# Two-layer dense GNN with residual add and layer normalization, blockwise

A Trainium2 kernel in raw Bass, and a series of changes to it. Each change is traced through the code, then its result is given.

The kernel computes both adjacency products in transposed form, with sixteen column blocks of 512 rows and a four-slot ring of adjacency chunks. The sync engine loads each chunk, ScalarE rounds it to `a_hi`, VectorE forms the remainder `a_lo`, and TensorE adds three products per tile into the PSUM sums `one`, `two` and `again`. Eight phases of two rows sum layer 1 and reuse or reload chunks for those layer 2 blocks whose `z` is known, parking partial sums in `side`; 22 closing windows add the last two blocks, apply the ReLU, add `x` on GpSimd, transpose, normalize and store. Counting semaphores order every hand-over between engines, with thresholds that are constants or come from a block, row, chunk or window number.

## The reference

~~~python
import numpy as np
import jax
import jax.numpy as jnp
def _softmax(x, axis=-1):
    return jax.nn.softmax(x, axis=axis)
def _gelu(x):
    return jax.nn.gelu(x, approximate=True)
def _silu(x):
    return jax.nn.silu(x)
def _sigmoid(x):
    return jax.nn.sigmoid(x)
def _layernorm(x, axis=-1, eps=1e-05):
    m = jnp.mean(x, axis=axis, keepdims=True)
    v = jnp.var(x, axis=axis, keepdims=True)
    return (x - m) / jnp.sqrt(v + eps)
def _scatter_add(tgt, idx, src, axis=0):
    return tgt.at[idx].add(src)
def _segment_sum(src, seg, n):
    return jax.ops.segment_sum(src, seg, n)
kernel_name = 'mk_adj_resnorm_d1_adj_r2_3fdbcf'
def setup_inputs(seed: int=0):
    np.random.seed(seed)
    _w = jnp.asarray
    def _rec_inputs():
        import jax
        import jax.numpy as jnp
        _gk = jax.random.key(seed)
        x = -0.000929 + 1 * jax.random.normal(jax.random.fold_in(_gk, 1), (8192, 128), jnp.float32)
        _a = jax.random.bernoulli(jax.random.fold_in(_gk, 2), 0.000976562, (8192, 8192))
        _a = jnp.logical_or(_a, jnp.eye(8192, dtype=bool))
        _af = _a.astype(jnp.float32)
        _af = _af * jax.random.uniform(jax.random.fold_in(_gk, 3), (8192, 8192), jnp.float32, 0.05, 1)
        adj = _af
        return (x, adj)
    x, adj = _rec_inputs()
    def _L0_gnn_setup():
        import jax, jax.numpy as jnp
        import numpy as np
        N = 4096
        D = 128
        key = jax.random.key(seed)
        kx, ka, kw1, kw2 = jax.random.split(key, 4)
        x = jax.random.normal(kx, (N, D), dtype=jnp.float32)
        A = jax.random.uniform(ka, (N, N), dtype=jnp.float32)
        s = 0.05
        W1 = jax.random.normal(kw1, (D, D), dtype=jnp.float32) * s
        b1 = jnp.zeros((D,), dtype=jnp.float32)
        W2 = jax.random.normal(kw2, (D, D), dtype=jnp.float32) * s
        b2 = jnp.zeros((D,), dtype=jnp.float32)
        return {'x': x, 'A': A, 'W1': W1, 'b1': b1, 'W2': W2, 'b2': b2}
    _L0_gnn_all = _L0_gnn_setup()
    _L0_gnn_in = {k: v for k, v in _L0_gnn_all.items() if k in ('W1', 'b1', 'W2', 'b2')}
    del _L0_gnn_all
    return {'x': x, 'adj': adj, 'L0_gnn_W1': _L0_gnn_in['W1'], 'L0_gnn_b1': _L0_gnn_in['b1'], 'L0_gnn_W2': _L0_gnn_in['W2'], 'L0_gnn_b2': _L0_gnn_in['b2']}
def reference(x, adj, L0_gnn_W1, L0_gnn_b1, L0_gnn_W2, L0_gnn_b2):
    import jax
    import jax.numpy as jnp
    def _L0_gnn_ref(x, A, W1, b1, W2, b2):
        import jax, jax.numpy as jnp
        import numpy as np
        N = 4096
        D = 128
        h = jax.nn.relu(jnp.matmul(A, jnp.matmul(x, W1)) + b1)
        h = jax.nn.relu(jnp.matmul(A, jnp.matmul(h, W2)) + b2)
        return h
    x = _layernorm(x + _L0_gnn_ref(x, adj, L0_gnn_W1, L0_gnn_b1, L0_gnn_W2, L0_gnn_b2), axis=-1)
    return x
_drawn_inputs = setup_inputs
def setup_inputs(seed=0):
    import zlib
    import numpy as np
    out = dict(_drawn_inputs(seed))
    spreads = {'L0_gnn_b1': (0.0, 0.1), 'L0_gnn_b2': (0.0, 0.1)}
    factors = {}
    for name, (base, spread) in spreads.items():
        noise = np.random.default_rng([zlib.crc32(name.encode()), seed]).standard_normal(out[name].shape)
        drawn = base * np.exp(spread * noise) if base else spread * noise
        out[name] = jnp.asarray(drawn.astype(out[name].dtype))
    for name, factor in factors.items():
        out[name] = (out[name] * factor).astype(out[name].dtype)
    return out
~~~

## The kernel

This version passes the check below.

~~~python
from contextlib import ExitStack
import concourse.bass as bass
from concourse import mybir
ALU = mybir.AluOpType
ACT = mybir.ActivationFunctionType
F32 = mybir.dt.float32
F32R = mybir.dt.float32r
P = 128
D = 128
BLOCK = 512
TILES = BLOCK // P
HALF = 2
CHUNKS = TILES // HALF
RING = 4
GROUP = 2
LAGS = 6
EPS = 1e-5
LAYER1, FUSED, AGAIN = "layer1", "fused", "again"
def row_plan(phase, blocks):
    known = GROUP * phase
    single = [(LAYER1, None, kb) for kb in range(known, blocks)]
    again = [(AGAIN, q, kb) for q in range(phase) for kb in range(known - GROUP, known)]
    fused = [(FUSED, None, kb) for kb in range(known)]
    begin = single[:-2][:2]
    light = begin + again + single[len(begin):-2]
    plan, used = [], 0
    for n, block in enumerate(light):
        plan.append(block)
        while used < len(fused) * (n + 1) // len(light):
            plan.append(fused[used])
            used += 1
    return plan + single[-2:]
class Row:
    def __init__(self, phase, blocks):
        self.phase, self.start = phase, GROUP * phase
        self.chunks = [(kind, q, kb, half) for kind, q, kb in row_plan(phase, blocks) for half in range(CHUNKS)]
        self.first, self.last = {}, {}
        for n, (kind, q, _, _) in enumerate(self.chunks):
            sums = {LAYER1: ["one"], FUSED: ["one", "two"], AGAIN: [q]}[kind]
            for s in sums:
                self.first.setdefault(s, n)
                self.last[s] = n
        self.leaving = sorted((s for s in self.last if s != "one"), key=lambda s: self.last[s])
        assert all(self.last[s] + RING < len(self.chunks) for s in self.leaving)
        assert len(self.chunks) % RING == 0
    def leaving_before(self, n):
        return [s for s in self.leaving if self.last[s] + RING == n]
    def row_of(self, q, r):
        return r + (GROUP * q - self.start)
def gnn_kernel(nc, a_t, x_t, w1, b1, w2, b2, ident, out):
    blocks = x_t.shape[1] // BLOCK
    phases = blocks // GROUP
    rows = [Row(p, blocks) for p in range(phases)]
    per_row = [len(r.chunks) for r in rows]
    in_dram = blocks * CHUNKS
    begins = [GROUP * sum(per_row[:p]) for p in range(phases + 1)]
    leaves = [GROUP * sum(len(r.leaving) for r in rows[:p]) for p in range(phases + 1)]
    closing = [(kb, half) for kb in range(blocks - GROUP, blocks) for half in range(CHUNKS)]
    assert len(closing) == RING and blocks % 2 == 0
    with ExitStack() as ctx:
        def sb(name, shape, dt=F32):
            return ctx.enter_context(nc.sbuf_tensor(name, shape, dt))
        def psum(name, shape):
            return ctx.enter_context(nc.psum_tensor(name, shape, F32))
        def sem(name):
            return ctx.enter_context(nc.semaphore(name))
        y_hi = sb("y_hi", [P, blocks, BLOCK], F32R)
        y_lo = sb("y_lo", [P, blocks, BLOCK], F32R)
        z_hi = sb("z_hi", [P, blocks, BLOCK], F32R)
        z_lo = sb("z_lo", [P, blocks, BLOCK], F32R)
        a_raw = sb("a_raw", [P, RING, HALF * BLOCK])
        a_hi = sb("a_hi", [P, RING, HALF * BLOCK], F32R)
        a_lo = sb("a_lo", [P, RING, HALF * BLOCK], F32R)
        side = sb("side", [P, blocks, BLOCK])
        row_t = sb("row_t", [P, 2, BLOCK])
        x_again = sb("x_again", [P, 2, BLOCK])
        result = sb("result", [P, 2, BLOCK])
        w1_sb = sb("w1_sb", [P, D])
        w2_sb = sb("w2_sb", [P, D])
        id_sb = sb("id_sb", [P, P])
        bias = sb("bias", [P, 2])
        stats = sb("stats", [P, TILES, 6])
        mean_var = sb("mean_var", [P, TILES, 2])
        eps = sb("eps", [P, 1])
        deviation = sb("deviation", [P, TILES])
        guess = sb("guess", [P, TILES])
        newton = sb("newton", [P, TILES])
        inverse = sb("inverse", [P, TILES])
        shift = sb("shift", [P, TILES])
        one = psum("one", [P, 2, BLOCK])
        two = psum("two", [P, BLOCK])
        again = psum("again", [P, 2, BLOCK])
        small = psum("small", [P, 2, BLOCK])
        w1_in, weights_in, eps_set = sem("w1_in"), sem("weights_in"), sem("eps_set")
        x_in = [sem(f"x_in{g}") for g in range(blocks)]
        a_in = [sem(f"a_in{s}") for s in range(RING)]
        a_hi_made = sem("a_hi_made")
        a_lo_made = sem("a_lo_made")
        a_used = sem("a_used")
        y_summed, y_hi_made, y_lo_made = sem("y_summed"), sem("y_hi_made"), sem("y_lo_made")
        h1_made = sem("h1_made")
        z_summed, z_hi_made, z_lo_made = sem("z_summed"), sem("z_hi_made"), sem("z_lo_made")
        two_left = sem("two_left")
        h2_summed, h2_made = sem("h2_summed"), sem("h2_made")
        x_again_in = [sem(f"x_again_in{s}") for s in range(2)]
        residual_made, turned, measured = sem("residual_made"), sem("turned"), sem("measured")
        variance_made, rooted, inverted = sem("variance_made"), sem("rooted"), sem("inverted")
        shift_made, result_made = sem("shift_made"), sem("result_made")
        stored = [sem(f"stored{s}") for s in range(2)]
        def turns(eng, turn):
            for p, row in enumerate(rows):
                if p == 0:
                    for r in range(GROUP):
                        turn(row, r * per_row[p], r, r > 0)
                    continue
                with eng.Fori(0, GROUP) as j:
                    turn(row, j * per_row[p] + begins[p], j + row.start, True)
        def windows(eng, window):
            def at(w):
                window(w, w % 2, lambda lag: 0 <= w - lag < blocks)
            for w in range(LAGS):
                at(w)
            with eng.Fori(LAGS // 2, blocks // 2) as i:
                for parity in range(2):
                    window(i * 2 + parity, parity, lambda lag: True)
            for w in range(blocks, blocks + LAGS):
                at(w)
        def closing_base(w):
            return w * len(closing) + begins[phases]
        block = ctx.enter_context(nc.Block())
        @block.sync
        def _(sp):
            def load(n, base, chunk, first=False):
                if not first:
                    sp.wait_ge(a_lo_made, base + (n - RING + 1))
                sp.dma_start(a_raw[:, n % RING, :], a_t[chunk, :, :]).then_inc(a_in[n % RING], 16)
            def load_x(kb):
                sp.dma_start(side[:, kb, :], x_t[:, kb * BLOCK:(kb + 1) * BLOCK]).then_inc(x_in[kb], 16)
            def turn(row, base, r, later):
                if not later:
                    sp.dma_start(w1_sb[:, :], w1).then_inc(w1_in, 16)
                    load_x(0)
                    load_x(1)
                for n, (kind, q, kb, half) in enumerate(row.chunks):
                    of = row.row_of(q, r) if kind == AGAIN else r
                    load(n, base, of * in_dram + (CHUNKS * kb + half), not later and n < RING)
                    if not later and n == 0:
                        sp.dma_start(w2_sb[:, :], w2).then_inc(weights_in, 16)
                        sp.dma_start(bias[:, 0:1], b1).then_inc(weights_in, 16)
                        sp.dma_start(bias[:, 1:2], b2).then_inc(weights_in, 16)
                        sp.dma_start(id_sb[:, :], ident).then_inc(weights_in, 16)
                    if not later and half == 0 and kb + 2 < blocks:
                        load_x(kb + 2)
            turns(sp, turn)
            def window(w, parity, has):
                for n, (kb, half) in enumerate(closing):
                    if has(0):
                        load(n, closing_base(w), w * in_dram + (CHUNKS * kb + half))
                    if n == 3 and has(5):
                        sp.wait_ge(result_made, w - 4)
                        sp.dma_start(out[w - 5, :, :], result[:, 1 - parity, :]).then_inc(stored[1 - parity], 16)
                    if n == 3 and has(2):
                        if has(4):
                            sp.wait_ge(residual_made, w - 3)
                        sp.dma_start(x_again[:, parity, :], x_t[:, bass.ds((w - 2) * BLOCK, BLOCK)])\
                            .then_inc(x_again_in[parity], 16)
            windows(sp, window)
            for parity in range(2):
                sp.wait_ge(stored[parity], 16 * (blocks // 2))
        @block.scalar
        def _(act):
            def round_chunk(n, base, first=False):
                act.wait_ge(a_in[n % RING], base * (16 // RING) + 16 * (n // RING + 1))
                if not first:
                    act.wait_ge(a_used, base + (n - RING + 1))
                nc.scalar.copy(a_hi[:, n % RING, :], a_raw[:, n % RING, :]).then_inc(a_hi_made, 1)
            def round_y(kb):
                act.wait_ge(y_summed, kb + 1)
                nc.scalar.copy(y_hi[:, kb, :], small[:, kb % 2, :]).then_inc(y_hi_made, 1)
            def round_z(r):
                act.wait_ge(z_summed, r + 1)
                nc.scalar.copy(z_hi[:, bass.ds(r, 1), :], small[:, 0:1, :]).then_inc(z_hi_made, 1)
            def relu_h2(r):
                act.wait_ge(h2_summed, r + 1)
                h2_t = side[:, bass.ds(r, 1), :]
                nc.scalar.activation(h2_t, h2_t, ACT.Relu, bias=bias[:, 1:2]).then_inc(h2_made, 1)
            nc.scalar.preload_act_table(ACT.Sqrt)
            def turn(row, base, r, later):
                for n in range(len(row.chunks)):
                    if later and n == 6:
                        round_z(r - 1)
                    if not later and n < 2:
                        round_y(n)
                    if not later and n >= 5 and n % 2 == 1:
                        round_y(n // 2)
                    round_chunk(n, base, not later and n < RING)
            turns(act, turn)
            def window(w, parity, has):
                for n in range(len(closing)):
                    if n == 0 and has(1) and not has(2):
                        round_z(blocks - 1)
                    if n == 1 and has(0) and has(2) or n == 0 and not has(0) and has(1):
                        relu_h2(w - 2)
                    if n == 2 and has(4):
                        act.wait_ge(shift_made, w - 3)
                        if has(6):
                            act.wait_ge(stored[parity], w * 8 - (32 + 8 * parity))
                    if n >= 2 and has(4):
                        for t in range(TILES // 2 * (n - 2), TILES // 2 * (n - 1)):
                            cols = slice(t * D, (t + 1) * D)
                            scaled = nc.scalar.activation(result[:, parity, cols], one[:, parity, cols], ACT.Identity,
                                                          scale=inverse[:, t:t + 1], bias=shift[:, t:t + 1])
                        if n == 3:
                            scaled.then_inc(result_made, 1)
                    if n == 3 and not has(0) and has(1):
                        relu_h2(w - 1)
                    if n == 3 and has(3):
                        if not has(4):
                            act.wait_ge(eps_set, 1)
                        act.wait_ge(variance_made, w - 2)
                        nc.scalar.activation(deviation[:, :], mean_var[:, :, 1], ACT.Sqrt, bias=eps[:, 0:1])\
                            .then_inc(rooted, 1)
                    if has(0):
                        round_chunk(n, closing_base(w))
            windows(act, window)
        @block.vector
        def _(dve):
            def rest_of_chunk(n, base):
                dve.wait_ge(a_hi_made, base + (n + 1))
                nc.vector.tensor_tensor(a_lo[:, n % RING, :], a_raw[:, n % RING, :], a_hi[:, n % RING, :],
                                        ALU.subtract).then_inc(a_lo_made, 1)
            def rest_of_y(kb):
                dve.wait_ge(y_hi_made, kb + 1)
                nc.vector.tensor_tensor(y_lo[:, kb, :], small[:, kb % 2, :], y_hi[:, kb, :],
                                        ALU.subtract).then_inc(y_lo_made, 1)
            def rest_of_z(r):
                dve.wait_ge(z_hi_made, r + 1)
                nc.vector.tensor_tensor(z_lo[:, bass.ds(r, 1), :], small[:, 0:1, :], z_hi[:, bass.ds(r, 1), :],
                                        ALU.subtract).then_inc(z_lo_made, 1)
            def make_h1(r, chunks, parity):
                dve.wait_ge(weights_in, 64)
                dve.wait_ge(a_used, chunks)
                nc.vector.tensor_scalar(row_t[:, 0, :], one[:, parity, :], bias[:, 0:1], 0.0, ALU.add, ALU.max)\
                    .then_inc(h1_made, 1)
            def take_out(s, row, base, r):
                dve.wait_ge(a_used, base + (row.last[s] + 1))
                of = r if s == "two" else row.row_of(s, r)
                total = side[:, bass.ds(of, 1), :]
                part = two[:, None, :] if s == "two" else again[:, s % 2:s % 2 + 1, :]
                if s == "two" or row.phase == 1:
                    nc.vector.tensor_copy(total, part).then_inc(two_left, 1)
                else:
                    nc.vector.tensor_tensor(total, part, total, ALU.add).then_inc(two_left, 1)
            nc.vector.memset(eps[:, :], EPS).then_inc(eps_set, 1)
            dve.wait_ge(eps_set, 1)
            nc.vector.memset(shift[:, :], 0.0).then_inc(two_left, 1)
            def turn(row, base, r, later):
                for n in range(len(row.chunks)):
                    if later and n == 3:
                        make_h1(r - 1, base, bass.ds((r - 1) % 2, 1))
                    if later and n == 6:
                        rest_of_z(r - 1)
                    if not later and n < 2:
                        rest_of_y(n)
                    if not later and n >= 5 and n % 2 == 1:
                        rest_of_y(n // 2)
                    for s in row.leaving_before(n):
                        take_out(s, row, base, r)
                    rest_of_chunk(n, base)
            turns(dve, turn)
            def window(w, parity, has):
                for n in range(len(closing)):
                    if n == 3 and has(0) and not has(1):
                        make_h1(blocks - 1, begins[phases], slice((blocks - 1) % 2, (blocks - 1) % 2 + 1))
                    if n == 0 and has(1) and not has(2):
                        rest_of_z(blocks - 1)
                    if n == 0 and has(4):
                        dve.wait_ge(rooted, w - 3)
                        if has(5):
                            dve.wait_ge(result_made, w - 4)
                        nc.vector.reciprocal(guess[:, :], deviation[:, :]).then_inc(inverted, 1)
                        dve.wait_ge(inverted, w * 4 - 15)
                        nc.vector.scalar_tensor_tensor(out=newton[:, :], in0=mean_var[:, :, 1], scalar=EPS,
                                                       in1=guess[:, :], op0=ALU.add, op1=ALU.mult)\
                            .then_inc(inverted, 1)
                        dve.wait_ge(inverted, w * 4 - 14)
                        nc.vector.scalar_tensor_tensor(out=newton[:, :], in0=newton[:, :], scalar=-0.5,
                                                       in1=guess[:, :], op0=ALU.mult, op1=ALU.mult)\
                            .then_inc(inverted, 1)
                        dve.wait_ge(inverted, w * 4 - 13)
                        nc.vector.scalar_tensor_tensor(out=inverse[:, :], in0=newton[:, :], scalar=1.5,
                                                       in1=guess[:, :], op0=ALU.add, op1=ALU.mult)\
                            .then_inc(inverted, 1)
                        dve.wait_ge(inverted, w * 4 - 12)
                        nc.vector.scalar_tensor_tensor(out=shift[:, :], in0=mean_var[:, :, 0], scalar=-1.0,
                                                       in1=inverse[:, :], op0=ALU.mult, op1=ALU.mult)\
                            .then_inc(shift_made, 1)
                    if n == 1 and has(3):
                        dve.wait_ge(turned, w - 2)
                        for t in range(TILES):
                            last = nc.vector.bn_stats(stats[:, t, :], one[:, 1 - parity, t * D:(t + 1) * D])
                        last.then_inc(measured, 1)
                        dve.wait_ge(measured, w - 2)
                    if n == (3 if has(0) else 0) and has(1):
                        dve.wait_ge(a_used, closing_base(w))
                        total = side[:, bass.ds(w - 1, 1), :]
                        nc.vector.tensor_tensor(total, again[:, 1 - parity:2 - parity, :], total, ALU.add)\
                            .then_inc(h2_summed, 1)
                    if has(0):
                        rest_of_chunk(n, closing_base(w))
                    if n == 1 and has(3):
                        for t in range(TILES):
                            last = nc.vector.bn_aggr(mean_var[:, t, :], stats[:, t, :])
                        last.then_inc(variance_made, 1)
            windows(dve, window)
        @block.gpsimd
        def _(pool):
            pool.wait_ge(z_summed, blocks)
            pool.wait_ge(weights_in, 64)
            def add_x(r, parity, first=False):
                if not first:
                    pool.wait_ge(turned, r - 1)
                pool.wait_ge(h2_made, r + 1)
                pool.wait_ge(x_again_in[parity], r * 8 + (16 - 8 * parity))
                nc.gpsimd.tensor_tensor(row_t[:, parity:parity + 1, :], side[:, bass.ds(r, 1), :],
                                        x_again[:, parity:parity + 1, :], ALU.add).then_inc(residual_made, 1)
            add_x(0, 0, True)
            add_x(1, 1, True)
            with pool.Fori(1, blocks // 2) as i:
                for parity in range(2):
                    add_x(i * 2 + parity, parity)
        @block.tensor
        def _(pe):
            def sum_chunk(n, base, targets, half, kb):
                slot = n % RING
                pe.wait_ge(a_lo_made, base + (n + 1))
                for t in range(HALF):
                    k = (HALF * half + t) * P
                    i = slice(t * BLOCK, (t + 1) * BLOCK)
                    for total, hi, lo, begins_here, ends_here in targets:
                        nc.tensor.matmul(total, lo[:, kb, k:k + P], a_hi[:, slot, i],
                                         start=begins_here and t == 0, stop=False)
                        nc.tensor.matmul(total, hi[:, kb, k:k + P], a_hi[:, slot, i], start=False, stop=False)
                        last = nc.tensor.matmul(total, hi[:, kb, k:k + P], a_lo[:, slot, i], start=False,
                                                stop=ends_here and t == HALF - 1)
                last.then_inc(a_used, 1)
            def sum_y(kb):
                pe.wait_ge(x_in[kb], 16)
                for t in range(TILES):
                    last = nc.tensor.matmul(small[:, kb % 2, t * D:(t + 1) * D], side[:, kb, t * P:(t + 1) * P],
                                            w1_sb[:, :], start=True, stop=True)
                last.then_inc(y_summed, 1)
            def sum_z(r):
                pe.wait_ge(weights_in, 64)
                pe.wait_ge(h1_made, r + 1)
                for t in range(TILES):
                    last = nc.tensor.matmul(small[:, 0, t * D:(t + 1) * D], row_t[:, 0, t * P:(t + 1) * P],
                                            w2_sb[:, :], start=True, stop=True)
                last.then_inc(z_summed, 1)
            def turn(row, base, r, later):
                if not later:
                    pe.wait_ge(w1_in, 16)
                    sum_y(0)
                    sum_y(1)
                left = (r - row.start) * len(row.leaving) + (leaves[row.phase] + 1)
                parity = r % 2 if row.phase == 0 else pe.snap(r % 2)
                for n, (kind, q, kb, half) in enumerate(row.chunks):
                    targets = []
                    if kind in (LAYER1, FUSED):
                        if not later and half == 0:
                            pe.wait_ge(y_lo_made, kb + 1)
                        targets.append((one[:, bass.ds(parity, 1), :], y_hi, y_lo,
                                        n == row.first["one"], n == row.last["one"]))
                    if kind == FUSED:
                        if n == row.first["two"]:
                            pe.wait_ge(two_left, left)
                        targets.append((two[:, :], z_hi, z_lo, n == row.first["two"], n == row.last["two"]))
                    if kind == AGAIN:
                        if n == row.first[q]:
                            pe.wait_ge(two_left, left + (row.leaving.index(q - 2) + 1 if q >= 2 else 0))
                        targets.append((again[:, q % 2, :], z_hi, z_lo, n == row.first[q], n == row.last[q]))
                    if kind in (FUSED, AGAIN) and half == 0:
                        pe.wait_ge(z_lo_made, kb + 1)
                    sum_chunk(n, base, targets, half, kb)
                    if later and n == 1:
                        sum_z(r - 1)
                    if not later and half == CHUNKS - 1 and kb + 2 < blocks:
                        sum_y(kb + 2)
            turns(pe, turn)
            def window(w, parity, has):
                for n, (kb, half) in enumerate(closing):
                    if has(0):
                        if n == 0 and has(2):
                            pe.wait_ge(h2_summed, w - 1)
                        elif n == 0:
                            pe.wait_ge(two_left, leaves[phases] + 1)
                        if kb == blocks - 1 and half == 0 and not has(1):
                            pe.wait_ge(z_lo_made, blocks)
                        sum_chunk(n, closing_base(w), [(again[:, parity, :], z_hi, z_lo, n == 0, n == RING - 1)],
                                  half, kb)
                        if n == 1 and not has(1):
                            sum_z(blocks - 1)
                    if n == 3 and has(2):
                        pe.wait_ge(residual_made, w - 1)
                        if has(4):
                            pe.wait_ge(result_made, w - 3)
                        for t in range(TILES):
                            last = nc.tensor.transpose(one[:, parity, t * D:(t + 1) * D],
                                                       row_t[:, parity, t * P:(t + 1) * P], id_sb[:, :])
                        last.then_inc(turned, 1)
            windows(pe, window)
def kernel(x, adj, L0_gnn_W1, L0_gnn_b1, L0_gnn_W2, L0_gnn_b2):
    import numpy as np
    import concourse.bacc as bacc
    from concourse.bass_utils import run_bass_kernel_spmd
    n = adj.shape[0]
    blocks = n // BLOCK
    a_t = np.asarray(adj).reshape(blocks, BLOCK, blocks, CHUNKS, HALF, P).transpose(0, 2, 3, 5, 4, 1)
    arrays = {
        "a_t": np.ascontiguousarray(a_t).reshape(blocks * blocks * CHUNKS, P, HALF * BLOCK),
        "x_t": np.ascontiguousarray(np.asarray(x).T),
        "w1": np.asarray(L0_gnn_W1),
        "b1": np.asarray(L0_gnn_b1).reshape(D, 1),
        "w2": np.asarray(L0_gnn_W2),
        "b2": np.asarray(L0_gnn_b2).reshape(D, 1),
        "ident": np.eye(P, dtype=np.float32),
    }
    nc = bacc.Bacc("TRN2", target_bir_lowering=False, num_devices=1, dynamic_dma_scratch_size=2048)
    ins = [nc.dram_tensor(name, a.shape, F32, kind="ExternalInput").ap() for name, a in arrays.items()]
    out = nc.dram_tensor("out", (blocks, P, BLOCK), F32, kind="ExternalOutput").ap()
    gnn_kernel(nc, *ins, out)
    result = run_bass_kernel_spmd(nc, [arrays], core_ids=[0]).results[0]["out"]
    return np.asarray(result).reshape(blocks, P, TILES, D).transpose(0, 2, 1, 3).reshape(n, D)
~~~

## The check

Each version is built for the chip and then run in the instruction-level simulator with its race detector on. The run must end, and the outputs must be finite and agree with the reference within bounds. A version can fail by a data race (a PSUM bank conflict among them), a semaphore race, a deadlock, NaN or inf, wrong values, a read of memory that it has not written, or a refusal by the build. The simulator fills memory that was never written with NaN and refuses most reads of bytes that still belong to an earlier tile.

## Change 1, to the kernel above

~~~diff
--- before.py
+++ after.py
@@ -14,15 +14,19 @@
 RING = 4
 GROUP = 2
 LAGS = 6
+ALIGN = 32
+EARLY = 4
 EPS = 1e-5
 LAYER1, FUSED, AGAIN = "layer1", "fused", "again"
 def row_plan(phase, blocks):
     known = GROUP * phase
-    single = [(LAYER1, None, kb) for kb in range(known, blocks)]
+    own, ahead = list(range(known, known + GROUP)), list(range(known + GROUP, blocks))
+    single = [(LAYER1, None, kb) for kb in (ahead[:-1] + own + ahead[-1:] if phase else own + ahead)]
     again = [(AGAIN, q, kb) for q in range(phase) for kb in range(known - GROUP, known)]
     fused = [(FUSED, None, kb) for kb in range(known)]
     begin = single[:-2][:2]
     light = begin + again + single[len(begin):-2]
+    paired = len(light) - (EARLY if GROUP * (phase + 1) == blocks else 0)
     plan, used = [], 0
     for n, block in enumerate(light):
         plan.append(block)
~~~

The change reorders the LAYER1 blocks in `row_plan` for phases 1 to 6, and adds the constants `ALIGN` and `EARLY` and a local `paired`. Two things are to be checked: whether `single` still holds each `kb` from `known` upward exactly once, also when `ahead` is empty, and whether `Row`'s `first`, `last` and `leaving` positions and the `z_lo_made` waits suit the resulting plan.

Phase 0 takes `own + ahead`, which is 0 to 15 ascending, the order in which the first row waits with `pe.wait_ge(y_lo_made, kb + 1)` and calls `sum_y(kb + 2)`. Phase 1 has `own` = 2, 3 and `ahead` = 4 to 15, so `single` is 4 to 14, then 2, 3, then 15: fourteen blocks, each once. In phase 7 `ahead` is empty, both of its slices are empty, and `own` = 14, 15 remains. Each `kb` from `known` upward stands once in `single`.

`Row` fills `first` and `last` from `kind` and `q`, and list lengths alone decide where blocks fall. In phase 1 the AGAIN blocks hold chunks 4 to 7 and `two` runs from chunk 14 to 31; 31 + 4 = 35 is below 36, so the assert holds; the lengths, and with them the positions, are unchanged in every phase. Row 2 waits for `z_lo_made` of 2 at chunk 6, after `sum_z(1)` at chunk 1, while VectorE runs `rest_of_z` before its own chunk 6. The moved LAYER1 blocks read `y_hi` and `y_lo`, for which TensorE already waited up to 16 in row 0. The reordered sums are therefore complete and ordered.

Verdict: it passes the check.

Result: the version passed the check.

## Change 2, to the kernel above

~~~diff
--- before.py
+++ after.py
@@ -140,7 +140,6 @@
                 if not later:
                     sp.dma_start(w1_sb[:, :], w1).then_inc(w1_in, 16)
                     load_x(0)
-                    load_x(1)
                 for n, (kind, q, kb, half) in enumerate(row.chunks):
                     of = row.row_of(q, r) if kind == AGAIN else r
                     load(n, base, of * in_dram + (CHUNKS * kb + half), not later and n < RING)
~~~

The change removes the `load_x(1)` call that preceded the chunk loop of the first row on the sync engine. Two things are to be checked: whether the remaining `load_x` calls increment every `x_in[kb]` on which `sum_y` waits, and whether each block of `side` is written before `sum_y` reads it.

On the sync engine the first row now issues `load_x(0)`, and then `load_x(kb + 2)` at each `half == 0` with `kb` from 0 to 13. The indices are 0 and 2 to 15, so fifteen of the sixteen `x_in` semaphores have a load, and `x_in[1]` stays at 0. TensorE opens the row with `sum_y(0)`, which raises `y_summed` to 1, and then `sum_y(1)`, whose `pe.wait_ge(x_in[kb], 16)` can never pass. It has not yet reached `sum_chunk`.

ScalarE finishes `round_y(0)` and chunk 0, then `round_y(1)` waits for `y_summed` of 2. VectorE finishes `rest_of_y(0)` and chunk 0, then waits in `rest_of_y(1)` for `y_hi_made` of 2. With `a_lo_made` at 1, the sync engine's load of chunk 5, which needs 2, stops as well.

At the second place, block 1 of `side` lacks its copy of `x_t` when `sum_y(1)` would read it. That fault is never met, because the wait stands directly before the matmuls. Every engine hangs behind TensorE, and the machine deadlocks.

Verdict: it deadlocks.

Result: the version deadlocked.

~~~text
DeadlockException: Deadlock detected!
simulate(): machine quiescent with 37 timeline(s) still parked — deadlock:
  core 0 I-3942: parked on SemWait { wait: SyncWait { sync_type: semaphore, id: 126, ant_name: Some("y_summed"), wait_mode: sem_ge_imm, wait_value: Some(2), wait_reg: None }, receive_overhead_ns: 8 }
  core 0 I-3944: parked on DeviceAcquire { device: Engine { engine: Activation, component: WAIT_STAGE }, role: OTHER, parts: DeviceParts { mask: 65535, mode: 0 } }
  core 0 I-3946: parked on DeviceAcquire { device: Engine { engine: Activation, component: WAIT_STAGE }, role: OTHER, parts: DeviceParts { mask: 65535, mode: 0 } }
  core 0 I-3948: parked on DeviceAcquire { device: Engine { engine: Activation, component: WAIT_STAGE }, role: OTHER, parts: DeviceParts { mask: 65535, mode: 0 } }
[cut]
~~~

## Change 3, to the kernel above

~~~diff
--- before.py
+++ after.py
@@ -212,8 +212,6 @@
                                                           scale=inverse[:, t:t + 1], bias=shift[:, t:t + 1])
                         if n == 3:
                             scaled.then_inc(result_made, 1)
-                    if n == 3 and not has(0) and has(1):
-                        relu_h2(w - 1)
                     if n == 3 and has(3):
                         if not has(4):
                             act.wait_ge(eps_set, 1)
~~~

The change removes from the scalar engine's `window` the `relu_h2(w - 1)` call made at `n == 3` when `has(0)` is false and `has(1)` is true. Two things are to be checked: whether the remaining `relu_h2(w - 2)` condition covers every block of `side` once, and whether `h2_made` reaches the `r + 1` that `add_x` awaits for every `r`.

The remaining condition is `n == 1 and has(0) and has(2) or n == 0 and not has(0) and has(1)`, and it calls `relu_h2(w - 2)`. Its first half holds in windows 2 to 15 and covers blocks 0 to 13. Its second half needs `w` at least 16 and `w - 1` below 16, so it holds in window 16 alone and covers block 14. The deleted call ran in that same window with `w - 1`, which is block 15. Fifteen blocks get their ReLU, once each.

So `h2_made` ends at 15. GpSimd's `add_x(15)` stops at `pool.wait_ge(h2_made, r + 1)`, which asks for 16, and `residual_made` stays at 15. TensorE's transpose in window 17 needs `residual_made` of 16, so `turned` stays at 15. VectorE needs `turned` of 16 at `n == 1` of window 18, and ScalarE needs `variance_made` of 16 at `n == 3` there, just after raising `result_made` to 15. The sync engine's store in window 20 waits for `result_made` of 16. All five engines stand still.

Verdict: it deadlocks.

Result: the version deadlocked.

~~~text
DeadlockException: Deadlock detected!
simulate(): machine quiescent with 14 timeline(s) still parked — deadlock:
  The program has branches, so an instruction said to be still to come may never run.
  Core 0: PL is stuck at I-14281 (FusedRegOps, just before kernel.py:323): h2_made (Sem135) is 15 and must be >= 16. Everything found on this core that adds to it has run; ACT I-6378 (Activation, kernel.py:186) is the last in program order.
  Core 0: SP is stuck at I-3932 (DMACopy, kernel.py:161): result_made (Sem145) is 15 and must be >= 16. ACT I
~~~
